# A change to a kernel

A Trainium2 kernel in raw Bass. Each change is traced through the code before it is run; then its result is given, and at the end why.

## The inputs

From the reference program:

~~~python
kernel_name = 'mk_flamingo_gated_d2_seqx_r4_423b48'
~~~

The reference program's inputs, by name, type and shape:

~~~text
x: float32 [8, 256, 512]
ctx_2048: float32 [8, 256, 512]
mask_BxS2_bk0: bool [8, 256]
g_xattn: float32 [2]
g_ffn: float32 [2]
L0_xattn_ssm_kernel: float32 [32, 512]
L0_xattn_D: float32 [32]
L0_ffn_w1: float32 [1408, 512]
L0_ffn_w2: float32 [1408, 512]
L0_ffn_w3: float32 [512, 1408]
L1_ffn_w1: float32 [2048, 512]
L1_ffn_w2: float32 [2048, 512]
L1_ffn_w3: float32 [512, 2048]
~~~

## The kernel

This version passes the check below. Parts that the changes do not touch are left out, as marked.

~~~python
from contextlib import ExitStack
import concourse.bass as bass
from concourse import mybir
ALU = mybir.AluOpType
ACT = mybir.ActivationFunctionType
F32 = mybir.dt.float32
BF16 = mybir.dt.bfloat16
FP16 = mybir.dt.float16
U8 = mybir.dt.uint8
AX = mybir.AxisListType
P = 128
MAGIC = 1.5 * 2.0 ** 23
QMAX = 127.0
# ... lines 14 to 16 left out
USCALE = 256.0
GSIZE = 64
def at(v, off, dims):
    return bass.AP(v.tensor, v.offset + off, [v.ap[0]] + dims)
def flamingo_two_layers(nc, xc, cx, ctxt_in, ctx_in, mask, g_xattn, g_ffn, taps_in, dskip, a_w, b_w, out):
    NT = xc.shape[0]
    L = xc.shape[2]
    B, C = ctx_in.shape[0], ctx_in.shape[1]
    H = taps_in.shape[0]
    E = C // H
    LB = L // P
    HALVES = C // P
    FA = a_w.shape[2] // LB
    FB = b_w.shape[2] // LB
    JA, JB = FA // P, FB // P
    G = 2
    NP = 36
# ... lines 34 to 37 left out
    TAP = taps_in.shape[1]
    AW = LB * FA
    AC = AW // 4
    BCH = 1024
    NBC = 3 * LB * FB // BCH
    PERW = NBC // 3
    NCB = FB // 512
    NGX, NGH = L // GSIZE, FB // GSIZE
    SC = 1.0 / float(L) ** 0.5
    CA = [(0, 512), (512, 512), (1024, 384)]
    UPA = [(2, 3), (0, 1), (4, 5)]
    CONV_ORDER = (2, 3, 0, 1)
    assert L == 512 and C == 256 and E == 8 and B == 8 and NT == H // G == B * HALVES and FA == 1408 and FB == 2048
    with ExitStack() as ctx:
        def sb(name, shape, dt=F32):
            return ctx.enter_context(nc.sbuf_tensor(name, shape, dt))
        def sem(name):
            return ctx.enter_context(nc.semaphore(name))
        x_sb = sb("x_sb", [P, NT, L])
        ident = sb("ident", [P, P])
        ones = sb("ones", [P, P])
        magic = sb("magic", [P, 2])
        gates = sb("gates", [P, 4])
# ... lines 61 to 66 left out
        neg_half = sb("neg_half", [P, 1])
        a_abs = sb("a_abs", [P, 3, 4])
        b_abs = sb("b_abs", [P, 3, PERW])
        tot = sb("tot", [P, 8])
        a_mean = sb("a_mean", [P, 4])
        a_inv = sb("a_inv", [P, 4])
# ... lines 73 to 82 stand in the diff
        R_B = R_F + 10240
        R_M = R_B + 12288
        SPACE = R_M + 4608
        arena = sb("phase_space", [P, SPACE])
        def view(off, shape, dt=F32):
            n = 1
            for s in shape:
                n *= s
            words = n if dt == F32 else n // 2
            v = arena[:, off:off + words]
            if dt != F32:
                v = v.bitcast(dt)
            if len(shape) == 1:
                return v
            names = "abcd"[:len(shape)]
            return v.rearrange(f"p ({' '.join(names)}) -> p {' '.join(names)}", **dict(zip(names, shape)))
# ... lines 99 to 104 left out
        prod = [[view(R_F + (2 * k + hh) * 32 * SLOTS, [32 * SLOTS]) for hh in range(G)] for k in range(2)]
# ... lines 106 to 112 stand in the diff
        fa_ti = [view(R_F + 2816 + k * FA // 2, [FA], BF16) for k in range(2)]
        fa_hT = [view(R_F + 4224 + k * FA // 2, [JA, P], BF16) for k in range(2)]
        fa_s = [view(R_F + 5632 + k * 512, [512]) for k in range(2)]
# ... lines 116 to 132 left out
        fb_h = [view(R_F + k * FB, [FB]) for k in range(2)]
        fb_s = [view(R_F + 4096 + k * 512, [512]) for k in range(2)]
        fb_xh = [view(R_F + 5120 + k * L, [L]) for k in range(2)]
        fb_gx = [view(R_F + 6144 + k * 4 * NGX, [4, NGX]) for k in range(2)]
        fb_gh = [view(R_F + 6208 + k * 4 * NGH, [4, NGH]) for k in range(2)]
# ... lines 138 to 144 left out
        def bank(i):
            return psum[:, i, :]
        def bank4(i):
            return psum[:, i, :].rearrange("p (k c) -> p k c", k=4)
        kpad = nc.dram_tensor("kpad", [H, TAP], F32, kind="Internal").ap()
        x2d = nc.dram_tensor("x_between", [HALVES, B, P, L], F32, kind="Internal").ap()
        out_t = out.rearrange("b (u p) l -> (b u) p l", p=P)
        s_gate = sem("gates_loaded")
# ... lines 153 to 158 stand in the diff
        s_tanh = sem("gates_done")
        s_xl = [sem(f"x_loaded{i}") for i in range(NT)]
        s_cx = [sem(f"context_loaded{i}") for i in range(2)]
        s_tp = [sem(f"toeplitz_loaded{i}") for i in range(2)]
# ... lines 163 to 166 left out
        s_qc = sem("conv_x_copied")
        s_kv = sem("pairs_ready")
        s_y = sem("conv_summed")
        s_prod = sem("products_ready")
        s_fold = sem("products_folded")
# ... lines 172 to 174 left out
        s_sq = sem("squares_ready")
        s_res = sem("heads_reduced")
# ... lines 177 to 199 left out
        f_r = sem("a_residual_done")
        f_st = [sem(f"x_stored{i}") for i in range(2)]
        s_b = [sem(f"b_weight_loaded{i}") for i in range(2)]
        s_bs = sem("b_weight_signed")
        s_ba = sem("b_weight_summed")
# ... lines 205 to 220 left out
        t_red = sem("b_sums_reduced")
        t_tot = sem("b_totals")
        t_fac = sem("b_factors")
        g_xn = sem("g_x_normed")
        g_x = sem("g_x_scale_steps")
# ... lines 226 to 233 left out
        g_h = sem("g_h_done")
        h_x = sem("g_h_steps")
        h_q = sem("h_rounded")
        h_u = sem("h_dequantised")
# ... lines 238 to 243 stand in the diff
        def ln_sums(dve, stage, n):
            nc.vector.bn_stats(ln_bn[:, stage, n % 2, :], x_sb[:, n, :]).then_inc(s_ln[stage], 1)
# ... lines 246 to 252 left out
        def ln_root(pool, stage, n):
            pool.wait_ge(s_ln[stage], 4 * n + 4)
            nc.gpsimd.tensor_tensor(ln_rs[:, stage, n:n + 1], ln_ve[:, stage, n:n + 1], neg_half[:, :], ALU.pow
                                    ).then_inc(s_rs[stage], 1)
# ... lines 257 to 269 left out
        with nc.Block() as block:
            @block.sync
            def _(sp):
                def load_context(n):
                    if n >= 2:
                        sp.wait_ge(s_kv, n - 1)
                        sp.wait_ge(s_sq, n - 1)
                    sp.dma_start(cx_sb[n % 2], cx[n]).then_inc(s_cx[n % 2], 16)
                def load_x(n):
                    sp.dma_start(x_sb[:, n, :], xc[n]).then_inc(s_xl[n], 16)
# ... lines 280 to 286 stand in the diff
                    if w == 2:
# ... lines 288 to 309 left out
                def load_b(j):
                    if j < 2:
                        sp.wait_ge(s_rt, NT)
                        sp.wait_ge(s_prod, 2 * NT)
                    else:
                        sp.wait_ge(s_ba, j - 1)
                    sp.dma_start(b_in[j % 2], b_w[j // PERW][:, (j % PERW) * BCH:(j % PERW + 1) * BCH]
                                 ).then_inc(s_b[j % 2], 16)
                def load_rows(b):
                    if b == 0:
                        sp.wait_ge(s_y, 2 * NT)
                    sp.dma_start(ctxT[:, b, :, :].rearrange("p l c -> p (l c)"), ctxt_in[b]).then_inc(c_ctx[b], 16)
                def load_memory(b):
                    if b == 0:
                        sp.wait_ge(f_up, 3 * NT)
                    if b == 2:
# ... lines 326 to 339 stand in the diff
                    if n + 2 < NT:
# ... lines 341 to 345 left out
                    if n + 2 < NT:
                        load_toeplitz(n + 2)
                    if n >= NT - 2:
                        turn_x(n + 2 - NT)
# ... lines 350 to 357 stand in the diff
                        sp.wait_ge(s_r0, NT)
                        sp.dma_start(mask_u8, mask.rearrange("b c -> (b c)").rearrange("(a n) -> a n", a=1)
# ... lines 360 to 383 stand in the diff
                    sp.wait_ge(g_hi, n + 1)
                    sp.wait_ge(g_lo, n + 1)
                    if n >= 2:
                        sp.wait_ge(g_up, n * NCB - NCB)
                    sp.dma_start_transpose(fb_qT[k].rearrange("p a k c -> p (a k) c"),
                                           fb_qp[k].rearrange("p a l -> p (a l)")).then_inc(g_xT[k], 16)
                def fb_turn_hidden(n, half):
                    k = n % 2
                    sp.wait_ge(h_hi, n * 4 + 2 * half + 2)
                    sp.wait_ge(h_lo, n * 4 + 2 * half + 2)
# ... lines 394 to 398 left out
                    for part in range(2):
                        sp.dma_start_transpose(fb_hT[k][:, part, half * JB // 2:(half + 1) * JB // 2, :],
# ... lines 401 to 407 stand in the diff
                    for half in range(2):
                        fb_turn_hidden(n, half)
            @block.gpsimd
            def _(pool):
                def pairs(n):
                    k = n % 2
                    pool.wait_ge(s_cx[k], 16 * (n // 2 + 1))
                    if n >= 2:
                        pool.wait_ge(s_y, 2 * n - 2)
                    rows = LB * G * B
# ... lines 418 to 423 left out
                def conv_offset(n):
                    pool.wait_ge(s_rs[0], n + 1)
                    nc.gpsimd.tensor_tensor(ln_off[:, n:n + 1], ln_nm[:, 0, n:n + 1], ln_rs[:, 0, n:n + 1], ALU.mult
                                            ).then_inc(s_off, 1)
# ... lines 428 to 462 left out
                def b_norm(n):
                    ln_root(pool, 3, n)
# ... lines 465 to 471 stand in the diff
                nc.gpsimd.memset(magic[:, 1:2], -MAGIC).then_inc(s_const, 1)
# ... lines 473 to 483 stand in the diff
                    if n + 1 < NT:
# ... lines 485 to 498 left out
                for t in range(NT + 1):
# ... lines 500 to 509 left out
                    if t == 4:
                        pool.wait_ge(c_mk, 16)
                        nc.gpsimd.tensor_scalar(at_neg, mask_u8.rearrange("p (b c) -> p b c", b=B), -1.0, -NEG,
                                                ALU.add, ALU.mult).then_inc(c_neg, 1)
                    if t >= NT - 2 and t < NT:
                        c_norm(t - (NT - 2))
                for i in range(NT):
                    if i + 2 < NT:
                        c_norm(i + 2)
                    if i == 6:
                        b_norm(0)
                    if i == 8:
                        b_norm(1)
                for n in range(NT):
                    if n + 2 < NT:
                        b_norm(n + 2)
                    pool.wait_ge(g_r, n + 1)
                    pool.dma_start(out_t[(n % B) * HALVES + n // B], x_sb[:, n, :]).then_inc(g_st[n % 2], 16)
                for k in range(2):
                    pool.wait_ge(g_st[k], 16 * (NT // 2))
            @block.tensor
# ... lines 531 to 542 stand in the diff
                    pe.wait_ge(s_prod, freed)
                    for lb in range(LB):
                        last = nc.tensor.transpose(bank4(to)[:, lb, :], res[n % 3][:, lb, :], ident[:, :])
                    last.then_inc(s_rt, 1)
                def conv_block(n, hh, lo):
                    for li in range(lo + 1):
                        last = nc.tensor.matmul(at(bank(4 * hh + lo), 0, [[64, B], [1, NP]]),
# ... lines 550 to 570 stand in the diff
                        w = TOT_STEP[n]
                        pe.wait_ge(s_red, w + 1)
                        nc.tensor.matmul(bank(4)[:, w:w + 1], ones[:, :], tot[:, w:w + 1], start=True, stop=True
                                         ).then_inc(s_tot, 1)
                    for lo in CONV_ORDER:
# ... lines 576 to 579 left out
                        last = conv_block(n, 1, lo)
# ... lines 581 to 595 left out
                def a_down_product(t):
                    pe.wait_ge(f_hT[t % 2], 16 * (t // 2 + 1))
                    if t >= 2:
                        pe.wait_ge(f_r, t - 1)
                    else:
                        pe.wait_ge(s_re, NT - 1 + t)
                    for c in range(JA):
                        last = nc.tensor.matmul(bank(6 + t % 2), fa_hT[t % 2][:, c, :], a_wT[2][:, c, :],
                                                start=(c == 0), stop=(c == JA - 1))
                    last.then_inc(f_dn, 1)
# ... lines 606 to 645 left out
                def b_chunk(n, c):
# ... lines 647 to 656 left out
                    for w in range(2):
                        for kk in range(2 * LB):
                            last = nc.tensor.matmul(bank(2 * (m % 3) + w), fb_qT[n % 2][:, kk % 2, kk // 2, :],
                                                    b_wT[w][:, kk // 2, c * 512:(c + 1) * 512],
                                                    start=(kk == 0), stop=(kk == 2 * LB - 1))
                    last.then_inc(g_up, 1)
                def b_down(n):
                    k = n % 2
                    if n >= 2:
                        pe.wait_ge(g_r, n - 1)
# ... lines 667 to 673 stand in the diff
                            for part in range(2):
                                last = nc.tensor.matmul(bank(6 + k), fb_hT[k][:, part, c, :], b_wT[2][:, c, :],
# ... lines 676 to 683 stand in the diff
                    if t == 0:
# ... lines 685 to 688 left out
                    if t >= 2:
                        a_down_product(t - 2)
# ... lines 691 to 700 stand in the diff
                        c_turn_x(i + 1)
                    if i == 1:
# ... lines 703 to 713 stand in the diff
                b_chunk(0, 1)
                readout(NT - 1)
                for n in range(NT):
                    if n >= 1:
# ... lines 718 to 734 stand in the diff
                                         at(src, 0, [[E, G], [2 * E, LB * B], [1, 4]]), ACT.Copy).then_inc(s_qc, 1)
                def square(n):
                    act.wait_ge(s_cx[n % 2], 16 * (n // 2 + 1))
                    if n >= 2:
                        act.wait_ge(s_y, 2 * n - 2)
                    kv_k = kv[n % 2].rearrange("p l g c -> p (l g c)")
                    nc.scalar.activation(at(kv_k, 0, [[NP, LB * G * B], [1, E]]),
                                         at(cx_sb[n % 2], 0, [[EX, LB * G * B], [1, E]]), ACT.Square).then_inc(s_sq, 1)
                def norm_q(n):
                    act.wait_ge(s_off, n + 1)
                    if n >= 2:
                        act.wait_ge(s_xt, n - 1)
                    nc.scalar.activation(xh_c[n % 2], x_sb[:, n, :], ACT.Identity, bias=ln_off[:, n:n + 1],
                                         scale=ln_rs[:, 0, n:n + 1]).then_inc(s_xh, 1)
# ... lines 749 to 785 left out
                def sign_b(j):
                    act.wait_ge(s_b[j % 2], 16 * (j // 2 + 1))
                    nc.scalar.activation(chunk_of(b_flat, j, BCH), b_in[j % 2], ACT.Sign).then_inc(s_bs, 1)
                    act.wait_ge(s_bs, j + 1)
                    nc.scalar.activation(b_in[j % 2], b_in[j % 2], ACT.Abs,
                                         accum_out=b_abs[:, j // PERW, j % PERW:j % PERW + 1]).then_inc(s_ba, 1)
# ... lines 792 to 805 left out
                def copy_p(i):
# ... lines 807 to 809 left out
                    nc.scalar.activation(at_pT[i % 2], bank4(4)[:, 0:HALVES, :], ACT.Copy).then_inc(c_pe, 1)
                def fb_round_x(n):
                    act.wait_ge(g_x, 8 * n + 8)
                    nc.scalar.activation(fb_q[n % 2], fb_q[n % 2], ACT.Identity, bias=magic[:, 0:1]).then_inc(g_q, 1)
                def fb_high_x(n):
                    act.wait_ge(g_u, n + 1)
                    if n >= 2:
# ... lines 817 to 822 stand in the diff
                act.dma_start(gates[:, 2:4], g_ffn.rearrange("(a n) -> a n", a=1).to_broadcast([P, 2])
# ... lines 824 to 835 stand in the diff
                for n in range(NT):
                    if n + 1 < NT:
                        copy_q(n + 1)
# ... lines 839 to 851 left out
                for t in range(NT):
# ... lines 853 to 857 left out
                        a_round_x(t + 3)
# ... lines 859 to 866 stand in the diff
                for i in range(NT):
                    softmax(i)
                    if i >= 1:
                        copy_p(i - 1)
# ... lines 871 to 882 stand in the diff
                    if c == 0:
# ... lines 884 to 893 stand in the diff
                    act.wait_ge(h_u, n * 2 + g // 2 + 1)
# ... lines 895 to 899 left out
# ... lines 900 to 905 stand in the diff
                    for half in range(2):
                        round_h(n, half)
# ... lines 908 to 910 left out
            def _(dve):
                def products(n, hh):
                    dve.wait_ge(s_y, 2 * n + hh + 1)
                    dve.wait_ge(s_qc, n + 1)
# ... lines 915 to 921 stand in the diff
                                            at(q, 0, [[EX, rows], [1, 4], [1, E]]), ALU.mult)
                    nc.vector.tensor_tensor(at(y, NP, [[64, rows], [E, 3], [1, E]]), at(y, E, [[64, rows], [E, 3], [1, E]]),
                                            at(q, 0, [[EX, rows], [0, 3], [1, E]]), ALU.mult)
                    nc.vector.tensor_tensor(at(pr, 32, [[SLOTS, rows], [4, 2], [1, 4]]),
                                            at(y, 32, [[64, rows], [0, 2], [1, 4]]),
                                            at(q, 4, [[EX, rows], [4, 2], [1, 4]]), ALU.mult).then_inc(s_fold, 1)
                    dve.wait_ge(s_fold, 2 * n + hh + 1)
                    side = at(pr, 1, [[SLOTS, rows], [9, 3], [1, E]])
                    nc.vector.tensor_tensor(side, side, at(y, NP, [[64, rows], [E, 3], [1, E]]), ALU.add).then_inc(s_prod, 1)
                def fold_heads(n, hh):
                    dve.wait_ge(s_prod, 2 * n + hh + 1)
                    pr = prod[n % 2][hh]
                    rows = LB * B
                    nc.vector.tensor_tensor(at(pr, 0, [[SLOTS, rows], [1, 16]]), at(pr, 0, [[SLOTS, rows], [1, 16]]),
                                            at(pr, 16, [[SLOTS, rows], [1, 16]]), ALU.add).then_inc(s_fold2, 1)
# ... lines 937 to 943 left out
                def a_scale_x(t):
                    k = t % 4
                    dve.wait_ge(f_xn, t + 1)
                    nc.vector.tensor_reduce(sm[:, k, 0:1], fa_xh[t % 2], AX.X, ALU.max, apply_absolute_value=True
                                            ).then_inc(f_xs, 1)
                    dve.wait_ge(f_xs, 4 * t + 1)
                    nc.vector.tensor_scalar(sm[:, k, 1:2], sm[:, k, 0:1], TINY, 1.0 / QMAX, ALU.max, ALU.mult
                                            ).then_inc(f_xs, 1)
                    dve.wait_ge(f_xs, 4 * t + 2)
                    nc.vector.reciprocal(sm[:, k, 2:3], sm[:, k, 1:2]).then_inc(f_xs, 1)
                    nc.vector.tensor_scalar(sm[:, k, 3:5], a_mean[:, 0:2], sm[:, k, 1:2], None, ALU.mult
                                            ).then_inc(f_xs, 1)
                def a_product(t, c):
# ... lines 957 to 964 stand in the diff
                                                   fa_s[m % 2][:, 0:w], ALU.mult, ALU.mult).then_inc(f_h, 1)
# ... lines 966 to 976 left out
                def a_residual(t):
                    dve.wait_ge(f_dn, t + 1)
                    dve.wait_ge(f_hs, 4 * t + 4)
                    nc.vector.scalar_tensor_tensor(x_sb[:, t, :], bank(6 + t % 2), sm[:, t % 4, 8:9], x_sb[:, t, :],
                                                   ALU.mult, ALU.add).then_inc(f_r, 1)
# ... lines 982 to 1008 left out
                def group_scales(src, gx, sm_k, s_steps, base):
# ... lines 1010 to 1015 left out
                    nc.vector.tensor_reduce(sm_k[0], gx[:, 1, :], AX.X, ALU.max).then_inc(s_steps, 1)
                    dve.wait_ge(s_steps, base + 3)
                    nc.vector.tensor_scalar(gx[:, 2, :], gx[:, 2, :], QMAX, None, ALU.mult).then_inc(s_steps, 1)
# ... lines 1019 to 1021 left out
                    nc.vector.tensor_scalar(gx[:, 3, :], gx[:, 1, :], sm_k[1], USCALE, ALU.mult, ALU.mult
                                            ).then_inc(s_steps, 1)
# ... lines 1024 to 1036 stand in the diff
                    k = n % 2
                    dve.wait_ge(g_q, n + 1)
                    dve.wait_ge(g_x, 8 * n + 7)
                    nc.vector.scalar_tensor_tensor(grouped(fb_q[k]), grouped(fb_q[k]), MAGIC,
                                                   spread(fb_gx[k][:, 3, :], NGX), ALU.subtract, ALU.mult
                                                   ).then_inc(g_u, 1)
                def fb_low_x(n):
                    dve.wait_ge(g_hi, n + 1)
                    nc.vector.tensor_tensor(fb_qp[n % 2][:, 1, :], fb_q[n % 2], fb_qp[n % 2][:, 0, :], ALU.subtract
                                            ).then_inc(g_lo, 1)
                def fb_product(n, c):
# ... lines 1048 to 1060 stand in the diff
                    for half in range(2):
                        cols, gr = slice(half * FB // 2, (half + 1) * FB // 2), slice(half * NGH // 2, (half + 1) * NGH // 2)
                        nc.vector.tensor_tensor(grouped(fb_t[k][:, cols]), grouped(fb_h[k][:, cols]),
                                                spread(fb_gh[k][:, 2, gr], NGH // 2), ALU.mult).then_inc(h_x, 1)
                def deq_h(n, half):
                    k = n % 2
                    dve.wait_ge(h_q, n * 2 + half + 1)
# ... lines 1068 to 1071 left out
                def low_h(n, g):
                    dve.wait_ge(h_hi, n * 4 + g + 1)
# ... lines 1074 to 1089 stand in the diff
                        a_weight_mean(TOT_STEP[n])
                    fold_heads(n, 0)
# ... lines 1092 to 1094 left out
                        nc.vector.reciprocal(a_inv[:, w:w + 1], a_mean[:, w:w + 1]).then_inc(s_mean, 1)
# ... lines 1096 to 1101 stand in the diff
                    if n + 1 in TOT_STEP:
# ... lines 1103 to 1119 stand in the diff
                    if t >= NT - 3:
# ... lines 1121 to 1124 left out
                    if t == 8:
                        dve.wait_ge(c_mk, 16)
                        nc.vector.tensor_reduce(valid[:, :], mask_u8.rearrange("p (b c) -> p b c", b=B), AX.X, ALU.max
# ... lines 1128 to 1137 stand in the diff
                        weight(i - 1)
                    if i == 1:
                        a_residual(NT - 1)
                    if i + 3 < NT:
# ... lines 1142 to 1163 stand in the diff
                c_residual(NT - 2)
                b_stats(NT - 3)
                c_residual(NT - 1)
                b_stats(NT - 2)
# ... lines 1168 to 1175 stand in the diff
                        fb_up_scales(n + 1)
# ... lines 1177 to 1182 left out
                    for half in range(2):
# ... lines 1184 to 1191 stand in the diff
    import concourse.bacc as bacc
    from concourse.bass_utils import run_bass_kernel_spmd
    x, c = np.asarray(inputs["x"]), np.asarray(inputs["ctx_2048"])
    B, C, L = x.shape
# ... lines 1196 to 1207 left out
        rows = [w.reshape(-1, L // P, P).transpose(2, 1, 0).reshape(P, -1) for w in (w1, w2)]
# ... lines 1209 to 1220 left out
~~~

## The check

Each version is built for the chip and then run in the instruction-level simulator with its race detector on. The run must end, and the outputs must be finite and agree with the reference within bounds. A version can fail by a data race, a semaphore race, a deadlock, NaN or inf, wrong values, a read of memory that it has not written, or a refusal by the build. The simulator fills memory that was never written with NaN and refuses most reads of bytes that still belong to an earlier tile.

## Change 1, to the kernel above

~~~diff
--- before.py
+++ after.py
@@ -73,10 +73,11 @@
         a_down = sb("a_down", [P, 1])
         b_fac = sb("b_fac", [P, 4])
         d_sb = sb("d_sb", [H, 1])
+        d_first = sb("d_first", [P, 2 * G])
         valid = sb("valid", [P, B])
         sm = sb("a_scalars", [P, 4, 12])
         asm = sb("attention_scalars", [P, 4, 4])
-        fb_sm = sb("b_scalars", [P, 2, 8])
+        fb_sm = sb("b_scalars", [P, 4, 8])
         R_A = 0
         R_C = 8448
         R_F = R_C + 8192
@@ -106,7 +107,7 @@
         toep = [view(R_C + 2 * NKV + 2 * NCX + k * G * L, [G, L]) for k in range(2)]
         w_in = [view(R_B + k * AW, [AW]) for k in range(2)]
         xh_c = [view(R_B + 2 * AW + k * L, [L]) for k in range(2)]
-        q_ext = [view(R_M + k * 768, [G, 384]) for k in range(2)]
+        q_ext = [view(off, [G, 384]) for off in (R_M, R_M + 768, R_F + 5120)]
         res = [view(R_M + 1536 + k * L, [LB, P]) for k in range(3)]
         rt = [view(R_M + 3072 + k * L, [L]) for k in range(2)]
         fa_h = [view(R_F + k * FA, [FA]) for k in range(2)]
@@ -153,6 +154,8 @@
         s_dk = sem("d_loaded")
         s_kin = sem("taps_loaded")
         s_dadd = sem("d_folded")
+        s_dfirst = sem("d_first_loaded")
+        s_tfix = sem("toeplitz_d_added")
         s_kpad = sem("taps_stored")
         s_id = sem("identity_zeroed")
         s_const = sem("constants_set")
@@ -238,6 +241,7 @@
         h_hi = sem("h_high")
         h_lo = sem("h_low")
         h_T = [[sem(f"h_transposed{i}_{half}") for half in range(2)] for i in range(2)]
+        g_ds = sem("g_down_scaled")
         g_dn = sem("g_down_done")
         g_r = sem("g_residual_done")
         g_st = [sem(f"stored{i}") for i in range(2)]
@@ -280,7 +284,9 @@
                 def load_toeplitz(n):
                     if n >= 2:
                         sp.wait_ge(s_y, 2 * n - 2)
-                    rows = kpad[n * G:n * G + G, :]
+                    if n == 2:
+                        sp.wait_ge(s_kpad, 16)
+                    rows = (kpad if n >= 2 else taps_in)[n * G:n * G + G, :]
                     sp.dma_start(toep[n % 2], bass.AP(rows.tensor, rows.offset, [[1, P], [TAP, G], [1, L]])
                                  ).then_inc(s_tp[n % 2], 16)
                 def load_weight(w, j):
@@ -326,14 +332,13 @@
                         sp.wait_ge(f_r, NT)
                     sp.dma_start(at_mem[b], ctx_in[b].rearrange("(u p) l -> p u l", p=P)).then_inc(c_mem[b], 16)
                 load_context(0)
+                load_toeplitz(0)
                 load_x(0)
                 load_x(1)
                 load_context(1)
+                load_toeplitz(1)
                 load_x(2)
-                sp.wait_ge(s_kpad, 16)
-                load_toeplitz(0)
                 load_x(3)
-                load_toeplitz(1)
                 for n in range(NT):
                     if n + 4 < NT:
                         load_x(n + 4)
@@ -350,8 +355,6 @@
                 for t in range(NT + 1):
                     if t < NT - 2:
                         turn_x(t + 2)
-                    if t < B:
-                        load_rows(t)
                     if t >= 1:
                         turn_hidden(t - 1)
                     if t == 2:
@@ -360,24 +363,28 @@
                                      .to_broadcast([P, B * C])).then_inc(c_mk, 16)
                     if t >= 3:
                         store_between(t - 3)
-                    if 2 <= t < NT - 1:
-                        load_b(t - 2)
+                    if t % 2 == 0 and t < NT:
+                        load_rows(t // 2)
+                    if t % 2 == 1 and 3 <= t < NT - 1:
+                        load_b((t - 3) // 2)
                     if 12 <= t < NT:
                         reload(2 * t - 24)
                         reload(2 * t - 23)
                 load_memory(0)
                 load_memory(1)
+                load_b(6)
+                load_b(7)
                 store_between(NT - 2)
                 store_between(NT - 1)
                 for b in range(2, B):
                     load_memory(b)
                     reload(B + b - 2)
-                    if b >= 3:
-                        load_b(NT - 6 + b)
+                    if b >= 4:
+                        load_b(b + 4)
                 reload(NT - 2)
-                load_b(NT + 2)
+                load_b(12)
                 reload(NT - 1)
-                for j in range(NT + 3, NBC):
+                for j in range(13, 2 * PERW):
                     load_b(j)
                 def fb_turn_x(n):
                     k = n % 2
@@ -401,7 +408,10 @@
                                                fb_tp[k][:, part, half * FB // 2:(half + 1) * FB // 2]
                                                ).then_inc(h_T[k][half], 16)
                 fb_turn_x(0)
+                load_b(2 * PERW)
                 fb_turn_x(1)
+                for j in range(2 * PERW + 1, NBC):
+                    load_b(j)
                 for n in range(NT):
                     if 1 <= n < NT - 1:
                         fb_turn_x(n + 1)
@@ -465,7 +475,6 @@
                     if n >= 2:
                         pool.wait_ge(g_x, 8 * (n - 2) + 8)
                     ln_norm(pool, 3, n, fb_xh[n % 2], g_xn)
-                nc.gpsimd.memset(neg_half[:, :], -0.5).then_inc(s_const, 1)
                 nc.gpsimd.memset(ident[:, :], 0.0).then_inc(s_id, 1)
                 nc.gpsimd.memset(ones[:, :], 1.0).then_inc(s_const, 1)
                 nc.gpsimd.memset(magic[:, 0:1], MAGIC).then_inc(s_const, 1)
@@ -473,11 +482,10 @@
                 pool.wait_ge(s_id, 1)
                 nc.gpsimd.affine_select(out=ident[:, :], in_=ident[:, :], compare_op=ALU.not_equal, fill=1.0,
                                         base=0, pattern=[[-1, P]], channel_multiplier=1).then_inc(s_const, 1)
+                nc.gpsimd.memset(neg_half[:, :], -0.5).then_inc(s_const, 1)
                 pool.wait_ge(s_const, 5)
-                ln_root(pool, 0, 0)
-                conv_offset(0)
                 pairs(0)
-                for n in (1, 2):
+                for n in range(3):
                     ln_root(pool, 0, n)
                     conv_offset(n)
                 for n in range(NT):
@@ -531,12 +539,11 @@
             def _(pe):
                 def turn_q(n):
                     pe.wait_ge(s_xh, n + 1)
-                    if n >= 1:
+                    if n >= 2:
                         pe.wait_ge(s_qc, n)
-                    if n >= 2:
                         pe.wait_ge(s_prod, 2 * n - 3)
                     for lb in range(LB):
-                        last = nc.tensor.transpose(bank4(0)[:, lb, :], xh_c[n % 2][:, lb * P:lb * P + P], ident[:, :])
+                        last = nc.tensor.transpose(bank4(4 if n == 1 else 0)[:, lb, :], xh_c[n % 2][:, lb * P:lb * P + P], ident[:, :])
                     last.then_inc(s_xt, 1)
                 def turn_result(n, to, freed):
                     pe.wait_ge(s_res, 2 * n + 2)
@@ -550,21 +557,38 @@
                                                 toep[n % 2][:, hh, (lo - li) * P:(lo - li + 1) * P],
                                                 kv[n % 2][:, li, hh, :], start=(li == 0), stop=(li == lo))
                     return last
+                def first_conv():
+                    pe.wait_ge(s_kv, 1)
+                    pe.wait_ge(s_sq, 1)
+                    pe.wait_ge(s_tfix, 2)
+                    conv_block(0, 0, 3)
+                    conv_block(0, 0, 2)
+                    turn_q(0)
+                    conv_block(0, 0, 1)
+                    pe.wait_ge(s_qc, 1)
+                    conv_block(0, 0, 0).then_inc(s_y, 1)
+                    turn_q(1)
+                    conv_block(0, 1, 3)
+                    conv_block(0, 1, 2)
+                    conv_block(0, 1, 1)
+                    pe.wait_ge(s_qc, 2)
+                    conv_block(0, 1, 0).then_inc(s_y, 1)
                 def conv(n):
                     if n + 1 < NT:
                         turn_q(n + 1)
                     pe.wait_ge(s_kv, n + 1)
                     pe.wait_ge(s_sq, n + 1)
-                    pe.wait_ge(s_tp[n % 2], 16 * (n // 2 + 1))
-                    if n >= 1:
-                        pe.wait_ge(s_prod, 2 * n - 1)
+                    if n == 1:
+                        pe.wait_ge(s_tfix, 4)
+                    else:
+                        pe.wait_ge(s_tp[n % 2], 16 * (n // 2 + 1))
+                    pe.wait_ge(s_prod, 2 * n - 1)
                     for lo in CONV_ORDER:
                         if lo == 0 and n + 1 < NT:
                             pe.wait_ge(s_qc, n + 2)
                         last = conv_block(n, 0, lo)
                     last.then_inc(s_y, 1)
-                    if n >= 1:
-                        pe.wait_ge(s_prod, 2 * n)
+                    pe.wait_ge(s_prod, 2 * n)
                     if n >= 2:
                         turn_result(n - 2, 5, 2 * n)
                     if n in TOT_STEP:
@@ -667,7 +691,7 @@
                     elif n == 0:
                         pe.wait_ge(c_r, NT)
                     else:
-                        pe.wait_ge(t_fac, 1)
+                        pe.wait_ge(t_fac, 2)
                     for half in range(2):
                         pe.wait_ge(h_T[k][half], 32 * (n // 2 + 1))
                         for c in range(half * JB // 2, (half + 1) * JB // 2):
@@ -676,8 +700,8 @@
                                                         start=(c == 0 and part == 0), stop=(c == JB - 1 and part == 1))
                     last.then_inc(g_dn, 1)
                 pe.wait_ge(s_const, 5)
-                turn_q(0)
-                for n in range(NT):
+                first_conv()
+                for n in range(1, NT):
                     conv(n)
                 for t in range(NT):
                     pe.wait_ge(f_xT[t % 4], 16 * (t // 4 + 1))
@@ -691,10 +715,11 @@
                     if t < 2:
                         turn_result(NT - 2 + t, 6 + t, 2 * NT)
                 c_turn_x(0)
-                a_down_product(NT - 2)
                 c_turn_x(1)
                 for i in range(NT):
                     scores(i)
+                    if i == 0:
+                        a_down_product(NT - 2)
                     if i >= 1:
                         turn_p(i - 1)
                     if 1 <= i < NT - 1:
@@ -703,11 +728,12 @@
                         a_down_product(NT - 1)
                     if i >= 2:
                         readout(i - 2)
-                    if i == NT - 1:
+                    if i == NT - 2:
                         pe.wait_ge(t_red, 1)
-                        nc.tensor.matmul(bank(7)[:, 0:3], ones[:, :], tot[:, 4:7], start=True, stop=True).then_inc(t_tot, 1)
+                        pe.wait_ge(f_r, NT)
+                        nc.tensor.matmul(bank(7)[:, 0:2], ones[:, :], tot[:, 4:6], start=True, stop=True).then_inc(t_tot, 1)
                 pe.wait_ge(g_xT[0], 16)
-                pe.wait_ge(s_bs, NBC)
+                pe.wait_ge(s_bs, 2 * PERW)
                 b_chunk(0, 0)
                 turn_p(NT - 1)
                 readout(NT - 2)
@@ -718,17 +744,24 @@
                         pe.wait_ge(g_xT[n % 2], 16 * (n // 2 + 1))
                     for c in range(2 if n == 0 else 0, NCB):
                         b_chunk(n, c)
-                    if n >= 1:
-                        b_down(n - 1)
+                    if n == 2:
+                        pe.wait_ge(s_bs, NBC)
+                    if n >= 2:
+                        b_down(n - 2)
+                    if n == 2:
+                        pe.wait_ge(t_red, 2)
+                        pe.wait_ge(t_fac, 1)
+                        nc.tensor.matmul(bank(7)[:, 2:3], ones[:, :], tot[:, 6:7], start=True, stop=True).then_inc(t_tot, 1)
+                b_down(NT - 2)
                 b_down(NT - 1)
             @block.scalar
             def _(act):
                 def copy_q(n):
                     act.wait_ge(s_xt, n + 1)
-                    if n >= 2:
-                        act.wait_ge(s_prod, 2 * n - 2)
-                    src = bank(0)
-                    dst = q_ext[n % 2].rearrange("p g c -> p (g c)")
+                    if n >= 3:
+                        act.wait_ge(s_fold, 2 * n - 4)
+                    src = bank(4 if n == 1 else 0)
+                    dst = q_ext[n % 3].rearrange("p g c -> p (g c)")
                     nc.scalar.activation(at(dst, 0, [[384, G], [EX, LB * B], [1, E]]),
                                          at(src, 0, [[E, G], [2 * E, LB * B], [1, E]]), ACT.Copy)
                     nc.scalar.activation(at(dst, E, [[384, G], [EX, LB * B], [1, 4]]),
@@ -817,6 +850,8 @@
                         act.wait_ge(g_xT[n % 2], 16 * (n // 2))
                     nc.scalar.activation(fb_qp[n % 2][:, 0, :], fb_q[n % 2], ACT.Copy).then_inc(g_hi, 1)
                 act.dma_start(kp_sb, taps_in).then_inc(s_kin, 16)
+                act.dma_start(d_first[:, :], dskip[0:2 * G].rearrange("(a n) -> a n", a=1).to_broadcast([P, 2 * G])
+                              ).then_inc(s_dfirst, 16)
                 act.dma_start(d_sb[:, :], dskip.rearrange("(h a) -> h a", a=1)).then_inc(s_dk, 16)
                 act.dma_start(gates[:, 0:2], g_xattn.rearrange("(a n) -> a n", a=1).to_broadcast([P, 2])
                               ).then_inc(s_gate, 16)
@@ -824,12 +859,12 @@
                               ).then_inc(s_gate, 16)
                 act.wait_ge(s_dadd, 1)
                 act.dma_start(kpad[:, :], kp_sb).then_inc(s_kpad, 16)
+                square(0)
+                norm_q(0)
+                norm_q(1)
+                copy_q(0)
                 act.wait_ge(s_gate, 32)
                 nc.scalar.activation(gates[:, :], gates[:, :], ACT.Tanh).then_inc(s_tanh, 1)
-                norm_q(0)
-                square(0)
-                norm_q(1)
-                copy_q(0)
                 act.wait_ge(s_tanh, 1)
                 act.wait_ge(s_const, 5)
                 act.wait_ge(s_kpad, 16)
@@ -859,8 +894,8 @@
                     a_silu(t, 2)
                     if t < 2:
                         copy_result(NT - 2 + t, 6 + t)
-                    if t >= 3:
-                        sign_b(t - 3)
+                    if t % 2 == 1 and t >= 5:
+                        sign_b((t - 5) // 2)
                 a_round_h(NT - 1)
                 c_copy_x(0)
                 c_copy_x(1)
@@ -871,12 +906,12 @@
                     if 2 <= i + 1 < NT:
                         if i + 1 >= 2:
                             c_copy_x(i + 1)
-                    if i == 10 or i == 13:
-                        fb_round_x((i - 10) // 3)
-                    if i == 11 or i == 14:
-                        fb_high_x((i - 10) // 3)
-                    if i >= 3 and NT - 6 + i < NBC:
-                        sign_b(NT - 6 + i)
+                    if 11 <= i < 13:
+                        fb_round_x(i - 11)
+                    if 13 <= i < 15:
+                        fb_high_x(i - 13)
+                    if 3 <= i < 13:
+                        sign_b(i + 3)
                 def fb_silu(n, c):
                     m = NCB * n + c
                     act.wait_ge(g_up, m + 1)
@@ -884,10 +919,10 @@
                         act.wait_ge(g_us, n + 1)
                     if m >= 2:
                         act.wait_ge(g_h, m - 1)
-                    nc.scalar.activation(fb_s[m % 2], bank(2 * (m % 3)), ACT.Silu, scale=fb_sm[:, n % 2, 2:3]
+                    nc.scalar.activation(fb_s[m % 2], bank(2 * (m % 3)), ACT.Silu, scale=fb_sm[:, n % 4, 2:3]
                                          ).then_inc(g_si, 1)
                 def round_h(n, half):
-                    act.wait_ge(h_x, n * 10 + 9 + half)
+                    act.wait_ge(h_x, n * 9 + 8 + half)
                     cols = fb_t[n % 2][:, half * FB // 2:(half + 1) * FB // 2]
                     nc.scalar.activation(cols, cols, ACT.Identity, bias=magic[:, 0:1]).then_inc(h_q, 1)
                 def high_h(n, g):
@@ -900,6 +935,8 @@
                 for n in range(NT):
                     for c in range(NCB):
                         fb_silu(n, c)
+                        if n < 2:
+                            sign_b(2 * PERW + NCB * n + c)
                         if c == 2 and 1 <= n < NT - 1:
                             fb_round_x(n + 1)
                             fb_high_x(n + 1)
@@ -915,7 +952,7 @@
                     if n >= 2:
                         dve.wait_ge(s_res, 2 * n - 3 + hh)
                     y = psum[:, 4 * hh:4 * hh + 4, :].rearrange("p l c -> p (l c)")
-                    q = q_ext[n % 2][:, hh, :]
+                    q = q_ext[n % 3][:, hh, :]
                     pr = prod[n % 2][hh]
                     rows = LB * B
                     nc.vector.tensor_tensor(at(pr, 0, [[SLOTS, rows], [E, 4], [1, E]]), at(y, 0, [[64, rows], [1, 32]]),
@@ -957,8 +994,10 @@
                     c0, w = CA[c]
                     m = 3 * t + c
                     dve.wait_ge(f_si, m + 1)
-                    if t < 2 and c == 0:
-                        dve.wait_ge(s_res, 2 * NT - 2 + 2 * t)
+                    if t == 0 and c == 0:
+                        dve.wait_ge(s_res, 2 * NT - 2)
+                    if t == 1 and c == 0:
+                        dve.wait_ge(s_res, 2 * NT)
                     if t >= 2 and c == 0:
                         dve.wait_ge(f_ti, t - 1)
                     nc.vector.scalar_tensor_tensor(fa_h[t % 2][:, c0:c0 + w], bank(UPA[c][1])[:, 0:w], sm[:, t % 4, 4:5],
@@ -1024,13 +1063,13 @@
                 def fb_scale_x(n):
                     k = n % 2
                     dve.wait_ge(g_xn, n + 1)
-                    group_scales(fb_xh[k], fb_gx[k], (fb_sm[:, k, 0:1], fb_sm[:, k, 1:2]), g_x, 8 * n)
+                    group_scales(fb_xh[k], fb_gx[k], (fb_sm[:, n % 4, 0:1], fb_sm[:, n % 4, 1:2]), g_x, 8 * n)
                     if n >= 2:
                         dve.wait_ge(g_hi, n - 1)
                     nc.vector.tensor_tensor(grouped(fb_q[k]), grouped(fb_xh[k]), spread(fb_gx[k][:, 2, :], NGX), ALU.mult
                                             ).then_inc(g_x, 1)
                 def fb_up_scales(n):
-                    k = n % 2
+                    k = n % 4
                     nc.vector.tensor_scalar(fb_sm[:, k, 2:4], b_fac[:, 0:2], fb_sm[:, k, 0:1], None, ALU.mult
                                             ).then_inc(g_us, 1)
                 def fb_deq_x(n):
@@ -1048,13 +1087,11 @@
                     m = NCB * n + c
                     dve.wait_ge(g_si, m + 1)
                     nc.vector.scalar_tensor_tensor(fb_h[n % 2][:, c * 512:(c + 1) * 512], bank(2 * (m % 3) + 1),
-                                                   fb_sm[:, n % 2, 3:4], fb_s[m % 2], ALU.mult, ALU.mult).then_inc(g_h, 1)
+                                                   fb_sm[:, n % 4, 3:4], fb_s[m % 2], ALU.mult, ALU.mult).then_inc(g_h, 1)
                 def scale_h(n):
                     k = n % 2
                     dve.wait_ge(g_h, n * NCB + NCB)
-                    group_scales(fb_h[k], fb_gh[k], (fb_sm[:, k, 4:5], fb_sm[:, k, 5:6]), h_x, n * 10)
-                    nc.vector.tensor_scalar(fb_sm[:, k, 6:7], fb_sm[:, k, 4:5], b_fac[:, 2:3], None, ALU.mult
-                                            ).then_inc(h_x, 1)
+                    group_scales(fb_h[k], fb_gh[k], (fb_sm[:, n % 4, 4:5], fb_sm[:, n % 4, 5:6]), h_x, n * 9)
                     if n >= 2:
                         dve.wait_ge(h_hi, n * 4 - 4)
                         dve.wait_ge(h_lo, n * 4 - 4)
@@ -1074,16 +1111,30 @@
                     nc.vector.tensor_tensor(fb_tp[n % 2][:, 1, g * 512:(g + 1) * 512], fb_t[n % 2][:, g * 512:(g + 1) * 512],
                                             fb_tp[n % 2][:, 0, g * 512:(g + 1) * 512], ALU.subtract).then_inc(h_lo, 1)
                 def b_residual(n):
+                    nc.vector.tensor_tensor(fb_sm[:, n % 4, 6:7], fb_sm[:, n % 4, 4:5], b_fac[:, 2:3], ALU.mult
+                                            ).then_inc(g_ds, 1)
+                    dve.wait_ge(g_ds, n + 1)
                     dve.wait_ge(g_dn, n + 1)
-                    dve.wait_ge(h_x, n * 10 + 8)
-                    nc.vector.scalar_tensor_tensor(x_sb[:, n, :], bank(6 + n % 2), fb_sm[:, n % 2, 6:7], x_sb[:, n, :],
+                    nc.vector.scalar_tensor_tensor(x_sb[:, n, :], bank(6 + n % 2), fb_sm[:, n % 4, 6:7], x_sb[:, n, :],
                                                    ALU.mult, ALU.add).then_inc(g_r, 1)
+                def fold_first_d(n):
+                    dve.wait_ge(s_tp[n], 16)
+                    for hh in range(G):
+                        diag = toep[n][:, hh, 0:P]
+                        nc.vector.scalar_tensor_tensor(diag, at(ident[:, :], P - 1, [[-1, P]]),
+                                                       d_first[:, n * G + hh:n * G + hh + 1], diag, ALU.mult, ALU.add
+                                                       ).then_inc(s_tfix, 1)
                 dve.wait_ge(s_dk, 16)
                 dve.wait_ge(s_kin, 16)
                 nc.vector.tensor_tensor(kp_sb[:, P - 1:P], kp_sb[:, P - 1:P], d_sb[:, :], ALU.add).then_inc(s_dadd, 1)
+                dve.wait_ge(s_dfirst, 16)
+                dve.wait_ge(s_const, 4)
+                fold_first_d(0)
                 for n in range(3):
                     dve.wait_ge(s_xl[n], 16)
                     ln_sums(dve, 0, n)
+                    if n == 1:
+                        fold_first_d(1)
                 for n in range(NT):
                     products(n, 0)
                     if n in TOT_STEP:
@@ -1096,6 +1147,8 @@
                     if n + 3 < NT:
                         dve.wait_ge(s_xl[n + 3], 16)
                         ln_sums(dve, 0, n + 3)
+                    if n >= NT - 3:
+                        a_scale_x(n + 3 - NT)
                     if n >= NT - 4:
                         a_stats(n + 4 - NT)
                     products(n, 1)
@@ -1103,17 +1156,20 @@
                         w = TOT_STEP[n + 1]
                         dve.wait_ge(s_wa, 4 * w + 4)
                         nc.vector.tensor_reduce(tot[:, w:w + 1], a_abs[:, w, :], AX.X, ALU.add).then_inc(s_red, 1)
-                    fold_heads(n, 1)
-                    if n >= NT - 3:
-                        a_scale_x(n + 3 - NT)
+                    if n < NT - 1:
+                        fold_heads(n, 1)
                 dve.wait_ge(s_tanh, 1)
                 nc.vector.tensor_tensor(a_down[:, :], a_mean[:, 2:3], gates[:, 2:3], ALU.mult).then_inc(s_tanh, 1)
                 dve.wait_ge(s_tanh, 2)
                 for t in range(NT):
                     a_product(t, 0)
+                    if t == 0:
+                        a_product(0, 1)
+                        fold_heads(NT - 1, 1)
                     if t < NT - 3:
                         a_scale_x(t + 3)
-                    a_product(t, 1)
+                    if t >= 1:
+                        a_product(t, 1)
                     if t < NT - 4:
                         a_stats(t + 4)
                     a_product(t, 2)
@@ -1128,10 +1184,11 @@
                                                 ).then_inc(c_val, 1)
                         dve.wait_ge(c_val, 1)
                         nc.vector.tensor_scalar(valid[:, :], valid[:, :], gates[:, 1:2], None, ALU.mult).then_inc(c_val, 1)
-                a_residual(NT - 2)
                 dve.wait_ge(c_val, 2)
                 for i in range(NT):
                     masked(i)
+                    if i == 0:
+                        a_residual(NT - 2)
                     if i >= 3:
                         c_residual(i - 3)
                     if i >= 1:
@@ -1142,22 +1199,22 @@
                         c_stats(i + 3)
                     if i >= 4:
                         b_stats(i - 4)
-                    if i == 10 or i == 13:
-                        fb_scale_x((i - 10) // 3)
-                    if i == 11 or i == 14:
-                        fb_deq_x((i - 10) // 3)
-                    if i == 12 or i == 15:
-                        fb_low_x((i - 10) // 3)
-                    if i == NT - 2:
-                        dve.wait_ge(s_ba, NBC)
-                        nc.vector.tensor_reduce(tot[:, 4:7], b_abs[:, :, :], AX.X, ALU.add).then_inc(t_red, 1)
-                dve.wait_ge(t_tot, 1)
-                nc.vector.tensor_scalar(b_fac[:, 0:3], bank(7)[:, 0:3], 1.0 / (FB * L), 1.0 / (QMAX * USCALE),
-                                        ALU.mult, ALU.mult).then_inc(t_fac, 1)
-                dve.wait_ge(t_fac, 1)
-                nc.vector.tensor_tensor(b_fac[:, 2:3], b_fac[:, 2:3], gates[:, 3:4], ALU.mult).then_inc(t_fac, 1)
-                fb_up_scales(0)
-                fb_up_scales(1)
+                    if 10 <= i < 12:
+                        fb_scale_x(i - 10)
+                    if 12 <= i < 14:
+                        fb_deq_x(i - 12)
+                    if 14 <= i < 16:
+                        fb_low_x(i - 14)
+                    if i == NT - 3:
+                        dve.wait_ge(s_ba, 2 * PERW)
+                        nc.vector.tensor_reduce(tot[:, 4:6], b_abs[:, 0:2, :], AX.X, ALU.add).then_inc(t_red, 1)
+                    if i == NT - 1:
+                        dve.wait_ge(t_tot, 1)
+                        nc.vector.tensor_scalar(b_fac[:, 0:2], bank(7)[:, 0:2], 1.0 / (FB * L), 1.0 / (QMAX * USCALE),
+                                                ALU.mult, ALU.mult).then_inc(t_fac, 1)
+                        dve.wait_ge(t_fac, 1)
+                        fb_up_scales(0)
+                        fb_up_scales(1)
                 c_residual(NT - 3)
                 weight(NT - 1)
                 b_stats(NT - 4)
@@ -1168,8 +1225,15 @@
                 b_stats(NT - 1)
                 for n in range(NT):
                     fb_product(n, 0)
-                    if n >= 2:
-                        b_residual(n - 2)
+                    if n == 3:
+                        dve.wait_ge(t_tot, 2)
+                        nc.vector.tensor_scalar(b_fac[:, 2:3], bank(7)[:, 2:3], 1.0 / (FB * L), 1.0 / (QMAX * USCALE),
+                                                ALU.mult, ALU.mult).then_inc(t_fac, 1)
+                        dve.wait_ge(t_fac, 2)
+                        nc.vector.tensor_tensor(b_fac[:, 2:3], b_fac[:, 2:3], gates[:, 3:4], ALU.mult).then_inc(t_fac, 1)
+                        dve.wait_ge(t_fac, 3)
+                    if n >= 3:
+                        b_residual(n - 3)
                     fb_product(n, 1)
                     if 1 <= n < NT - 1:
                         fb_scale_x(n + 1)
@@ -1184,8 +1248,11 @@
                         deq_h(n, half)
                     for g in range(4):
                         low_h(n, g)
-                b_residual(NT - 2)
-                b_residual(NT - 1)
+                    if n == 1:
+                        dve.wait_ge(s_ba, NBC)
+                        nc.vector.tensor_reduce(tot[:, 6:7], b_abs[:, 2, :], AX.X, ALU.add).then_inc(t_red, 1)
+                for n in range(NT - 3, NT):
+                    b_residual(n)
 _INS = ["ctx_2048", "mask_BxS2_bk0", "g_xattn", "g_ffn"]
 def kernel(**inputs):
     import numpy as np
~~~

### Trace

1. Hunks in order.
 - Allocation: adds `d_first`; `fb_sm` grows to 4 slots; `q_ext` gets a third buffer at `R_F + 5120`.
 - Semaphores: adds `s_dfirst`, `s_tfix`, `g_ds`.
 - SP: Toeplitz loads 0 and 1 come from `taps_in`; `load_rows`, `load_b` and `fb_turn_x` are re-spaced.
 - Pool prologue: `neg_half` is set last; `pairs(0)` goes before the offsets.
 - PE: `first_conv` replaces `conv(0)`; `turn_q(1)` uses bank 4; `t_fac` threshold 2; totals split over bank 7 columns 0:2 and 2:3; `b_down` lags by two.
 - ACT: `copy_q` uses `n % 3`; the prologue is reordered; `sign_b`, `fb_round_x` and `fb_high_x` move.
 - DVE: `fold_first_d`; `a_scale_x`, `fold_heads` and `a_residual` move; `h_x` counts 9 per tile; `b_residual` lags by three; `b_fac` is split.

2. `d_first` and the diagonal. ACT loads 4 skip values and increments `s_dfirst` by 16; `fold_first_d(n)` waits for it and for `s_tp[n]` at 16. The operand `at(ident[:, :], P - 1, [[-1, P]])` reads `ident[p, 127 - j]`, which is 1 where p + j = 127. `toep[p, j]` holds tap p + j, and the old fold wrote tap `P - 1`, so it is the same tap. Is `ident` finished at `s_const` 4? Pool increments for ones, two magics, `affine_select`, then `neg_half`, so 4 covers the identity. `neg_half` is read only after `pool.wait_ge(s_const, 5)`. Closed.

3. Later Toeplitz loads. n = 2 waits `s_y` 2 and `s_kpad` 16; conv 0 waited `s_tfix` 2 before reading `toep[0]`. n = 3 waits `s_y` 4, and conv 1 waited `s_tfix` 4. Closed by `pe.wait_ge(s_tfix, 4)`.

4. `first_conv` banks. Blocks for hh = 0 write banks 3, 2, 1, 0; `turn_q(0)` writes bank 0, and `pe.wait_ge(s_qc, 1)` precedes the block into bank 0. `turn_q(1)` writes bank 4; the hh = 1 blocks write 7, 6, 5, and bank 4 waits `s_qc` 2. ACT reads bank 4 only for n = 1. Then `turn_q(2)` writes bank 0 after `s_prod` 1, so after `products(0, 0)`. No collision.

5. `q_ext` reuse. `copy_q(3)` overwrites slot 0, last read by `products(0, 1)`. It waits `s_fold` 2·3 − 4 = 2, the second increment, placed on the last product that reads `q`. Slot 2 spans `R_F + 5120` to 5888. It overlaps `fa_hT[1]` and `fa_s[0]`, which belong to the next phase; its last conv tile is n = 14. The `SLOTS` value and the `a_up` wait are left out, so this is not fully settled on the printed lines.

6. `load_b` against `sign_b`. ACT signs j = 0..5 at t = 5, 7, …, 15; j = 6..15 at i = 3..12; j = 16..23 in the first two B tiles. SP loads 0..5 at t = 3..13, then 6..15, then 16, then 17..23. `load_b(8)` waits `s_ba` 7, reached at ACT i = 3, with memories 0..4 already requested. `load_b(18)` waits `s_ba` 17, given by `sign_b(16)` after `fb_silu(0, 0)`, and `g_xT[0]` is requested before that. The first B product waits `s_bs` 16, which covers weights 0 and 1. No cycle here.

7. `h_x`. `group_scales` on x uses 7 steps (8 per tile with the final multiply), so h has 7 + 2 = 9. `round_h` waits `9n + 8 + half`: 8 and 9 for n = 0. Consistent.

8. `b_fac` and bank 7. DVE reads columns 0:2 after `t_tot` 1. PE writes column 2 at n = 2 after `t_fac` 1. DVE reads it at n = 3 and increments to 2; `b_down(1)` at PE n = 3 waits `t_fac` 2, after the chunks DVE needs. Ordered.

9. `fb_sm` slots. Tile n+1 at iteration n uses slot (n+1) % 4, last used by tile n−3, whose `b_residual(n - 3)` comes earlier in the same DVE iteration. Closed.

10. Does anything else consume `g_r` on the old schedule? The unchanged Pool loop is `b_norm(n + 2)`, then `pool.wait_ge(g_r, n + 1)`, then the output DMA. Only `b_residual` increments `g_r`. The new DVE loop is `if n >= 3: b_residual(n - 3)`, while `if 1 <= n < NT - 1: fb_scale_x(n + 1)` is unchanged and waits `dve.wait_ge(g_xn, n + 1)` with its own n.

11. By hand. Before its last loop Pool has issued `b_norm(0)` and `b_norm(1)`.
 - Pool n = 0 issues `b_norm(2)`, then stops at `g_r >= 1`.
 - DVE n = 0 makes no residual and no `fb_scale_x`.
 - DVE n = 1 runs `fb_scale_x(2)`, needing `g_xn` 3, which `b_norm(2)` supplies.
 - DVE n = 2 runs no residual, since 2 < 3. It then reaches `fb_scale_x(3)`, which waits `g_xn` 4.
 - That fourth count belongs to `b_norm(3)`, in Pool n = 1, behind Pool's stop at `g_r >= 1`.
 - `g_r` 1 comes from `b_residual(0)`, at DVE n = 3, behind DVE's stop.

12. Could the cycle be escaped? The body of `ln_norm` is left out, but it receives `g_xn`, and tile n waits `n + 1`, so one count per tile is what the printed waits require. Printed `b_norm` calls outside the loop exist only for tiles 0 and 1. In the old lag of two, `b_residual(0)` ran at DVE n = 2 between `fb_product(2, 0)` and `fb_scale_x(3)`, which fed Pool just in time. The new lag removes that. Pool's wait sits in its own stream ahead of `b_norm(3)`, so nothing on Pool can pass it.

13. Other engines after the stall. PE's `b_down(0)` at n = 2 only supplies `g_dn`; it cannot increment `g_r`. ACT and SP cannot either.

14. Weighing. The doubt in step 5 rests on unseen lines and shows no fault. The wait cycle between DVE at `fb_scale_x(3)` and Pool at `g_r >= 1` is certain on every schedule. The forecast is a hang early in the B phase, before any output tile is stored.

Verdict before the run: it deadlocks (chance of passing: 3 in 100).

### Result

The version deadlocked.

~~~text
DeadlockException: Deadlock detected!
simulate(): machine quiescent with 16 timeline(s) still parked — deadlock:
  Core 0: DVE waits for PL, PL waits for DVE.
  Core 0: DVE is stuck at I-7377 (TensorReduce, kernel.py:1049): g_x_normed (Sem22
~~~

## Trying a fix

Step 11 found it: the message's DVE stuck in a `TensorReduce` on `g_x_normed`, "DVE waits for PL, PL waits for DVE", is its `fb_scale_x(3)` against Pool's `g_r` 1. The message is cut at "Sem22", before any count. Pool must issue `b_norm(3)` before that stop.

~~~diff
--- before.py
+++ after.py
@@ -529,7 +529,8 @@
                     if i == 8:
                         b_norm(1)
+                b_norm(2)
                 for n in range(NT):
-                    if n + 2 < NT:
-                        b_norm(n + 2)
+                    if n + 3 < NT:
+                        b_norm(n + 3)
                     pool.wait_ge(g_r, n + 1)
                     pool.dma_start(out_t[(n % B) * HALVES + n // B], x_sb[:, n, :]).then_inc(g_st[n % 2], 16)
~~~

DVE tile m needs `b_norm(m + 1)`, now behind only `g_r` m - 2, which `b_residual(m - 3)` gives earlier in the same tile. The two `fb_xh` slots stay guarded: `b_norm(n + 3)` waits `g_x` 8n + 16, reached by `fb_scale_x(n + 1)`. Each tile is still normed once. The risk is a later fault that the hang hid, in the third tile's totals, the bank 7 handover or left-out hidden-transpose waits; the printed counts agree, so passing is likely. Chance of passing: 87 in 100.

The patched version passed the check.

The pass confirms the forecast; the patched version was not run on a chip. The printed message names neither the tile nor Pool's wait: that they are `fb_scale_x(3)` and `g_r` 1 is read from the code, and the pass bears it out. The patch cures the fault: the norm now runs three tiles ahead of the store, matching the new lag, and nothing of the change is given up. "Pool must issue `b_norm(3)` before that stop" is too strong: DVE could instead run `b_residual(0)` before `fb_scale_x(3)`, at the price of the longer lag.

## Why change 1 failed

Each engine's stream is in order, as the code relies on, so a wait holds back everything that its engine issues later. Pool's norms ran two tiles ahead of its stores, and this matched the old residual lag of two; the change lengthened one distance and left the other.

The Trainium skill's page on debugging hangs lists an unsatisfiable set of semaphore waits as a cause of hangs, so a chip would hang too (not run).

The trace in hindsight. The forecast was right. Steps 10 to 12 decided it, and they hold. Step 12 rested on the left-out body of `ln_norm`, inferring one `g_xn` count per tile from the printed waits; the reported wait on `g_x_normed` agrees. Step 7 likewise rested on partly left-out lines of `group_scales`. The doubt in step 5, over `SLOTS` and the left-out up-product wait, is not settled by the deadlock; the patched version keeps that buffer and passed the simulator with its race detector on, so the check found no fault there, but the deciding lines are not printed and it was not run on a chip.

To carry over. When a change makes a consumer lag one more tile, recheck every other engine that waits on that consumer's semaphore before producing a later tile. Where the consumer needs that tile before it gives the awaited count, the order must change, for example by letting the look-ahead grow with the lag or by having the consumer give the count earlier.
